# A change to a kernel

A Trainium2 kernel in raw Bass for eight cores. Each change is traced through the code before it is run; then its result is given, and at the end why.

## The inputs

From the reference program:

~~~python
kernel_name = 'mk_seq_preln_d1_jaxref_1024_ed2715'
def setup_inputs(seed: int = 0):
    np.random.seed(seed)
    _w = jnp.asarray
    def _L0_attn_setup():
        import jax, jax.numpy as jnp
        import numpy as np
        B, S, E, H = (2, 2048, 1024, 16)
        D = E // H
        key = jax.random.key(seed)
        ks = jax.random.split(key, 8)
        hidden_states = jax.random.normal(ks[0], (B, S, E), dtype=jnp.float32)
        Wq = jax.random.normal(ks[1], (E, E), dtype=jnp.float32) * 0.02
        Wk = jax.random.normal(ks[2], (E, E), dtype=jnp.float32) * 0.02
        Wv = jax.random.normal(ks[3], (E, E), dtype=jnp.float32) * 0.02
        bq = jnp.zeros((E,), jnp.float32)
        bk = jnp.zeros((E,), jnp.float32)
        bv = jnp.zeros((E,), jnp.float32)
        eye = jnp.eye(E, dtype=jnp.float32)
        Wfq = eye + jax.random.normal(ks[4], (E, E), dtype=jnp.float32) * 0.02
        Wfk = eye + jax.random.normal(ks[5], (E, E), dtype=jnp.float32) * 0.02
        bfq = jnp.zeros((E,), jnp.float32)
        bfk = jnp.zeros((E,), jnp.float32)
        return dict(hidden_states=hidden_states, Wq=Wq, bq=bq, Wk=Wk, bk=bk, Wv=Wv, bv=bv, Wfq=Wfq, bfq=bfq, Wfk=Wfk, bfk=bfk)
    _L0_attn_in = _L0_attn_setup()
    def _L0_ffn_setup():
        import jax, jax.numpy as jnp
        import numpy as np
        HIDDEN = 1024
        INNER = 4096
        def _weight_quant(w):
            scale = 1.0 / jnp.clip(jnp.mean(jnp.abs(w)), 1e-05)
            wq = jnp.clip(jnp.round(w * scale), -1.0, 1.0) / scale
            return w + jax.lax.stop_gradient(wq - w)
        def _act_quant(x):
            scale = 127.0 / jnp.clip(jnp.max(jnp.abs(x), axis=-1, keepdims=True), 1e-05)
            xq = jnp.clip(jnp.round(x * scale), -128.0, 127.0) / scale
            return x + jax.lax.stop_gradient(xq - x)
        def _bitlinear(x, w):
            return jnp.einsum('bsi,oi->bso', _act_quant(x), _weight_quant(w))
        key = jax.random.key(seed)
        k0, k1, k2, k3 = jax.random.split(key, 4)
        x = jax.random.normal(k0, (4, 2048, HIDDEN), dtype=jnp.float32)
        w_gate = jax.random.normal(k1, (INNER, HIDDEN), dtype=jnp.float32) / np.sqrt(HIDDEN)
        w_up = jax.random.normal(k2, (INNER, HIDDEN), dtype=jnp.float32) / np.sqrt(HIDDEN)
        w_down = jax.random.normal(k3, (HIDDEN, INNER), dtype=jnp.float32) / np.sqrt(INNER)
        return {'x': x, 'w_gate': w_gate, 'w_up': w_up, 'w_down': w_down}
    _L0_ffn_in = _L0_ffn_setup()
    _d = {
        "L0_attn_hidden_states": _L0_attn_in["hidden_states"],
        "L0_attn_Wq": _L0_attn_in["Wq"],
        "L0_attn_bq": _L0_attn_in["bq"],
        "L0_attn_Wk": _L0_attn_in["Wk"],
        "L0_attn_bk": _L0_attn_in["bk"],
        "L0_attn_Wv": _L0_attn_in["Wv"],
        "L0_attn_bv": _L0_attn_in["bv"],
        "L0_attn_Wfq": _L0_attn_in["Wfq"],
        "L0_attn_bfq": _L0_attn_in["bfq"],
        "L0_attn_Wfk": _L0_attn_in["Wfk"],
        "L0_attn_bfk": _L0_attn_in["bfk"],
        "L0_ffn_w_gate": _L0_ffn_in["w_gate"],
        "L0_ffn_w_up": _L0_ffn_in["w_up"],
        "L0_ffn_w_down": _L0_ffn_in["w_down"],
    }
    _x0 = _d["L0_attn_hidden_states"]
    _d["L0_attn_hidden_states"] = jax.random.normal(jax.random.fold_in(jax.random.key(seed), 1), (4, 4096, 1024), dtype=_x0.dtype)
    del _x0
    return _d
~~~

## The kernel

This version passes the check below. Parts that the changes do not touch are left out, as marked.

~~~python
import numpy as np
import ml_dtypes
import concourse.bass as bass
import concourse.mybir as mybir
from concourse.bass_utils import run_bass_kernel_spmd
from contextlib import ExitStack
F32 = mybir.dt.float32
F16 = mybir.dt.float16
BF16 = mybir.dt.bfloat16
I32 = mybir.dt.int32
F8 = mybir.dt.float8e4
AX = mybir.AxisListType.X
ALU = mybir.AluOpType
ACTF = mybir.ActivationFunctionType
bfd = ml_dtypes.bfloat16
D = 1024
CH = D // 128
DI = 4096
NPAIR = 8
PSTR = 130
EPS = 1e-5
TQ = 16
TKV = 32
NQ = TQ * 128
ROUND32 = 12582912.0
ROUND16 = 1536.0
DEFER = 5
NE = 8
NWST = 4
NWF = 3
NP1 = 10
LAG = 3
NXF = 6
class Token:
    def __init__(self, name):
        self.name = name
        self.sem = None
        self.val = None
class Program:
    COUNT = {"tensor": "cPE", "vector": "cDV", "scalar": "cAC",
             "gpsimd": "cGP"}
    def __init__(self):
        self.lists = {"tensor": [], "vector": [], "scalar": [], "sync": [],
                      "gpsimd": []}
        self.tokens = {}
        self.count = {}
    def at(self, *name):
        if name not in self.tokens:
            self.tokens[name] = Token(name)
        return self.tokens[name]
    def put(self, eng, fn, after=(), done=None, sem=None):
        by = 16 if sem else 1
        sem = sem or (self.COUNT[eng] if done else None)
        if sem:
            self.count[sem] = self.count.get(sem, 0) + by
        if done:
            tok = self.at(*done)
            assert tok.val is None, done
            tok.sem, tok.val = sem, self.count[sem]
        self.lists[eng].append((fn, tuple(a for a in after if a), sem, by))
    def run(self, eng, e, sems):
        seen = {}
        for fn, after, sem, by in self.lists[eng]:
            need = {}
            for tok in after:
                assert tok.val is not None, tok.name
                if tok.val > seen.get(tok.sem, 0):
                    need[tok.sem] = max(need.get(tok.sem, 0), tok.val)
            seen.update(need)
            need = list(need.items())
            for s, v in need[:-1]:
                e.wait_ge(sems[s], v)
            inst = fn(e)
            if need:
                inst.wait_op(sems[need[-1][0]], need[-1][1], "sem-ge")
            if sem:
                inst.then_inc(sems[sem], by)
def build_nc():
    nc = bass.Bass("TRN2", target_bir_lowering=False,
                   dynamic_dma_scratch_size=1024)
    P = Program()
    at = P.at
    def ext(name, shape, dt=F32):
        return nc.dram_tensor(name, shape, dt, kind="ExternalInput")
    x_own, x_oth = ext("x_own", [NQ, D]), ext("x_oth", [NQ, D])
    w_in = {n: ext(n, [D, D]) for n in ("wk", "wfkT", "wvT", "wq", "wfqT")}
    bk8, bq8 = ext("bk8", [128, CH]), ext("bq8", [128, CH])
    b_in = {n: ext(n, [D]) for n in ("bfk", "bfq", "bv")}
    wg_in, wu_in = ext("wgT", [D, DI]), ext("wuT", [D, DI])
    wd_in = ext("wdT", [DI, D])
    id_b, id_h = ext("id_b", [128, 128], BF16), ext("id_h", [128, 128], F16)
    y_out = nc.dram_tensor("y", [NQ, D], F32, kind="ExternalOutput")
    s_eq = nc.dram_tensor("s_eq", [TQ * D, 128], BF16, kind="Internal")
    s_hq = nc.dram_tensor("s_hq", [2 * DI, 128], BF16, kind="Internal")
    top = [1152]
    def region(size):
        top[0] += size
        assert top[0] <= 229344, top[0]
        return top[0] - size
    def sb(name, n, dt, off):
        return nc.alloc_sbuf_tensor_at(name, [128, n], dt, offset=off)
    rSM = region(4096)
    rWG, rWU, rWC = region(32768), region(32768), region(32768)
    rWV, rXR, rLG = region(16384), region(16384), region(8192)
    rXT, rXH, rVS = region(16384), region(6144), region(4160)
    rBB, rKV, rTM = region(8192), region(2112), region(4096)
    rBV, rEL, rWS = region(4096), region(2048), region(8192 * NWST)
    rHQ = region(4096)
    identb = sb("identb", 128, BF16, rSM)
    identh = sb("identh", 128, F16, rSM + 256)
    ones = sb("ones", 128, F32, rSM + 512)
    b8 = sb("b8", 2 * CH, F32, rSM + 1024)
    cst = sb("cst", 8, F32, rSM + 1088)
    absc = sb("absc", 48, F32, rSM + 1152)
    msum = sb("msum", 16, F32, rSM + 1344)
    bnst = sb("bnst", 4 * 12, F32, rSM + 1408)
    mv = sb("mv", 4 * 2, F32, rSM + 1600)
    rr = sb("rr", 4, F32, rSM + 1632)
    nm = sb("nm", 8, F32, rSM + 1664)
    zk = sb("zk", 2, F32, rSM + 1696)
    rz = sb("rz", 2, F32, rSM + 1728)
    ks = sb("ks", 8, F32, rSM + 1760)
    rden = sb("rden", 16, F32, rSM + 1792)
    bn2 = sb("bn2", 12, F32, rSM + 1856)
    mv2 = sb("mv2", 2, F32, rSM + 1920)
    l2 = sb("l2", 16, F32, rSM + 1952)
    hmx = sb("hmx", 8, F32, rSM + 2016)
    hsc = sb("hsc", 32, F32, rSM + 2176)
    nw = sb("nw", 2, F32, rSM + 2112)
    lnv = sb("lnv", 4, F32, rSM + 2144)
    wnat = sb("wnat", CH * D, BF16, rWG)
    wfT = sb("wfT", CH * D, BF16, rWG + 16384)
    wg8 = sb("wg8", CH * DI, F8, rWG)
    stage = sb("stage", 8 * D, F32, rWU)
    wu8 = sb("wu8", CH * DI, F8, rWU)
    wcq = sb("wcq", CH * D, BF16, rWC)
    wck = sb("wck", CH * D, BF16, rWC + 16384)
    wd8 = sb("wd8", 32 * D, F8, rWC)
    wv = sb("wv", CH * D, BF16, rWV)
    vra = sb("vra", 4 * D, F32, rWC)
    vrb = sb("vrb", 4 * D, F32, rWS)
    hmid = sb("hmid", DI, F32, rWV)
    xr = sb("xr", 4 * D, F32, rXR)
    lg = sb("lg", 2 * D, F32, rLG)
    hqs = sb("hqs", DI, BF16, rLG)
    xTs = [sb(f"xT{k}", D, BF16, o) for k, o in enumerate(
        [rXT, rXT + 2048, rXT + 4096, rXT + 6144, rXT + 8192, rXT + 10240,
         rHQ, rHQ + 2048])]
    eqs = [sb(f"eq{k}", D, BF16, o) for k, o in enumerate(
        [rHQ, rXT + 10240, rXT + 12288, rXT + 14336, rHQ + 2048])]
    NEQ = len(eqs)
    brep = sb("brep", 2 * CH * 128, BF16, rXT + 12288)
    silu = sb("silu", 2 * 512, F32, rXT + 8192)
    hqTa = sb("hqTa", DI, BF16, rXT)
    hqTb = sb("hqTb", DI, BF16, rBB)
    hqTc = sb("hqTc", 2 * D, BF16, rXT + 12288)
    hqTd = sb("hqTd", 2 * D, BF16, rHQ)
    xh = sb("xh", D, BF16, rXH)
    ek = sb("ek", 2 * D, BF16, rXH + 2048)
    aqT = sb("aqT", 2 * D, BF16, rXH)
    aq16 = sb("aq16", D, F16, rXH + 4096)
    vst = sb("vst", 2 * NPAIR * PSTR, BF16, rVS)
    eld = [sb("eld0", D, BF16, rEL), sb("eld1", D, BF16, rVS)]
    bkc = sb("bkc", D, F32, rBB)
    bqc = sb("bqc", D, F32, rBB + 4096)
    kvs = sb("kvs", NPAIR * PSTR, BF16, rKV)
    bvb = sb("bvb", D, F32, rBV)
    tmp = sb("tmp", D, F32, rTM)
    wst = sb("wst", NWST * 2048, F32, rWS)
    xr2 = sb("xr2", 2 * D, F32, rWS + 8192 * (NWST - 1))
    def hqT_at(t, c):
        if t % 3 < 2:
            b = (hqTa, hqTb)[t % 3]
        else:
            b, c = (hqTc, hqTd)[c // 16], c % 16
        return b, c * 128
    def xf(t, a=0, b=D):
        s = t % NXF
        r = xr if s < 4 else xr2
        s = s % 4
        return r[:, s * D + a:s * D + b]
    def xT_of(i):
        return xTs[i if i < NE else (i - NE) % 5]
    def vraw(i):
        return (vra if i < 4 else vrb)[:, (i % 4) * D:(i % 4 + 1) * D]
    sems = {}
    st = ExitStack()
    ps = st.enter_context(nc.psum_tensor("ps", [128, 4096], F32))
    AB = [ps[:, 0:1024], ps[:, 1024:2048]]
    G = [ps[:, 0:512], ps[:, 512:1024]]
    U = [ps[:, 1024:1536], ps[:, 1536:2048]]
    T = ps[:, 2048:2560]
    Tb, Th = T.bitcast(BF16), T.bitcast(F16)
    KB = [ps[:, 2560:3072], ps[:, 3072:3584], ps[:, 3584:4096]]
    def pe(fn, after=(), done=None):
        P.put("tensor", fn, after, done)
    def dv(fn, after=(), done=None):
        P.put("vector", fn, after, done)
    def ac(fn, after=(), done=None):
        P.put("scalar", fn, after, done)
    def gp(fn, after=(), done=None):
        P.put("gpsimd", fn, after, done)
    def sp(sem, out, in_, after=(), done=None):
        P.put("sync", lambda e: e.dma_start(out, in_), after, done, sem)
    def spt(sem, out, in_, after=(), done=None):
        P.put("sync", lambda e: e.dma_start(out, in_, transpose=True), after,
              done, sem)
    def acd(sem, out, in_, after=(), done=None):
        P.put("scalar", lambda e: e.dma_start(out, in_), after, done, sem)
    chunks = []
    wnat3 = wnat[...].rearrange("p (j d) -> p j d", d=D)
    def rows(name, j, dst):
        return (name, j, w_in[name].ap()[j * 128:(j + 1) * 128, :],
                lambda s: s, dst[:, j * D:(j + 1) * D])
    def block(b, h):
        return ("wk", 2 * b + h,
                w_in["wk"].ap()[h * 512:(h + 1) * 512,
                                b * 256:(b + 1) * 256]
                .rearrange("(j p) c -> p j c", p=128),
                lambda s: s.rearrange("p (j c) -> p j c", c=256),
                wnat3[:, 4 * h:4 * h + 4, b * 256:(b + 1) * 256])
    chunks += [rows("wvT", j, wv) for j in range(CH)]
    chunks += [rows("wfkT", j, wfT) for j in range(CH)]
    chunks += [block(b, h) for b in range(4) for h in range(2)]
    for j in range(CH):
        chunks += [rows("wq", j, wnat), rows("wfqT", j, wfT)]
    NV = 24
    chunk_id = {(c[0], c[1]): n for n, c in enumerate(chunks)}
    def cast_of(name, j):
        return at("cast", chunk_id[name, j])
    def slot_of(n):
        return stage[:, (n % 8) * D:(n % 8 + 1) * D]
    def load_chunk(n):
        name, j, src, view, _ = chunks[n]
        sp(f"dS{n % 8}", view(slot_of(n)), src,
           [at("cast", n - 8) if n >= 8 else None], ("chunk", n))
    def on_dve(n):
        return n >= 8 and (n % 2 == 0 if n < NV else n % 4 != 3)
    def cast_chunk(n, engs="va"):
        name, j, _, view, o_ = chunks[n]
        if ("v" if on_dve(n) else "a") not in engs:
            return
        i_ = view(slot_of(n))
        after = [at("chunk", n)]
        if n >= NV:
            after.append(at("BK"))
        if on_dve(n):
            dv(lambda e: e.tensor_copy(o_, i_), after, ("cast", n))
        else:
            ac(lambda e: e.activation(o_, i_, ACTF.Copy, bias=0.0, scale=1.0),
               after, ("cast", n))
    WI = [wg_in, wu_in, wd_in]
    def unit_src(w, u):
        if w < 2:
            c, h = u // 2, u % 2
            return WI[w].ap()[c * 128:(c + 1) * 128, h * 2048:(h + 1) * 2048]
        return wd_in.ap()[u * 256:(u + 1) * 256, :].rearrange(
            "(c p) i -> p c i", p=128)
    def unit_dst(w, u):
        return (wg8, wu8, wd8)[w][:, u * 2048:(u + 1) * 2048]
    units = [(1, w, u) for w in range(2) for u in range(16)]
    own = [(2, w, u) for w in range(2) for u in range(16)]
    for u in range(NP1):
        own[4 * u + 3:4 * u + 3] = [(1, 2, u)]
    units += own
    NA = len(units)
    units += [(1, 2, u) for u in range(NP1, 16)] + [(2, 2, u) for u in range(16)]
    unit_id = {k: n for n, k in enumerate(units)}
    cq_slot = {5 + m: m for m in range(9)}
    slot_len = [4 + (4 if i >= NE else 0) +
                (4 if i in cq_slot or TQ <= i < TKV - DEFER else 0)
                for i in range(TKV - 2)]
    slot_units = {i: [] for i in range(TKV)}
    for n in range(NA):
        want = sum(slot_len[:3]) + (n + 1) * sum(slot_len[3:]) / NA
        slot_units[next(i for i in range(TKV - 2) if sum(
            slot_len[:i + 1]) >= want - 1e-6)].append(n)
    unit_slot = {n: i for i, l in slot_units.items() for n in l}
    NB = len([n for n in range(NA) if unit_slot[n] < NE])
    wslot_of = [2 + n % 2 if n < NB else (n - NB) % NWST if n < NA else
                (n - NA) % NWF for n in range(len(units))]
    before = {}
    for n, s in enumerate(wslot_of):
        earlier = [m for m in range(n) if wslot_of[m] == s]
        before[n] = (at("unit", earlier[-1]) if earlier else
                     at("VE", 2 * s + 5) if s < 2 else None)
    last_x = max(m for m in range(len(units)) if wslot_of[m] == NWST - 1)
    def wslot(n):
        s = wslot_of[n]
        return wst[:, s * 2048:(s + 1) * 2048]
    def unit_load(n, put=None):
        ps_, w, u = units[n]
        dst = wslot(n)
        if w == 2:
            dst = dst.rearrange("p (c i) -> p c i", i=D)
        (put or sp)(f"dW{wslot_of[n]}", dst, unit_src(w, u), [before[n]],
                    ("wld", n))
    def unit_gp(n):
        ps_, w, u = units[n]
        if ps_ == 2:
            b = wslot(n)
            gp(lambda e: e.tensor_scalar(
                b, b, msum[:, 4 + w:5 + w], ROUND32, op0=ALU.mult,
                op1=ALU.add), [at("wld", n), at("scale", w)], ("usc", n))
    def unit_ac(n):
        ps_, w, u = units[n]
        b = wslot(n)
        if ps_ == 1:
            k = 16 * w + u
            ac(lambda e: e.activation(
                b, b, ACTF.Abs, bias=0.0, scale=1.0,
                accum_out=absc[:, k:k + 1]), [at("wld", n)], ("unit", n))
        else:
            o = unit_dst(w, u)
            after = [at("usc", n)]
            if w == 0 and u == 0:
                after += [at("CQ", 8)]
            if w == 1 and u == 0:
                after += [at("cast", len(chunks) - 1),
                          at("cast", len(chunks) - 2)]
            if w == 2 and u == 0:
                after += [at("Q", TQ - 1)]
            ac(lambda e: e.activation(
                o, b, ACTF.Sign, bias=cst[:, 1:2], scale=1.0,
                saturate=False), after, ("unit", n))
    def mean_dv1(w):
        dv(lambda e: e.reduce_sum(msum[:, w:w + 1],
                                  absc[:, 16 * w:16 * w + 16], axis=AX),
           [at("unit", unit_id[1, w, 15])], ("msum", w))
    def mean_pe(w, tfree):
        pe(lambda e: e.matmul(T[:, 0:1], ones[...], msum[:, w:w + 1],
                              start=True, stop=True),
           [at("msum", w), tfree], ("MN", w))
    def mean_dv2(w):
        dv(lambda e: e.tensor_scalar(
            msum[:, 12 + w:13 + w], T[:, 0:1], 1.0 / (D * DI), EPS,
            op0=ALU.mult, op1=ALU.max), [at("MN", w)], ("mean", w))
        dv(lambda e: e.reciprocal(msum[:, 4 + w:5 + w],
                                  msum[:, 12 + w:13 + w]),
           [at("mean", w)], ("scale", w))
        f = 1.0 / 127.0 if w < 2 else 1.0
        dv(lambda e: e.tensor_scalar(
            msum[:, 8 + w:9 + w], msum[:, 12 + w:13 + w], f, None,
            op0=ALU.mult), [at("mean", w)], ("deq", w))
    ffn_units = {}
    n1 = NA
    for t, at_oc in enumerate([(1, 2, 3, 4, 5, 6), (3, 4, 6, 7),
                               (2, 3, 4, 5, 6, 7), (2, 3, 4, 5, 6, 7)]):
        ffn_units[t] = {oc: n1 + k for k, oc in enumerate(at_oc)}
        n1 += len(at_oc)
    assert n1 == len(units)
    mean_at = {unit_slot[unit_id[1, w, 15]] + 1: w for w in range(2)}
    def xsrc(i):
        t, src = (i, x_oth) if i < TQ else (i - TQ, x_own)
        return src.ap()[t * 128:(t + 1) * 128, :]
    slot_q = {i: i - TQ for i in range(TQ, TKV - DEFER)}
    late_q = list(range(TQ - DEFER, TQ))
    item_no = [0]
    bank_free = [at("VR", 0), at("VR", 1)]
    item_bank = {}
    def item(key, lhs, rhs, after, done, freed, bank=None):
        b = item_no[0] % 2 if bank is None else bank
        item_no[0] += 1
        item_bank[key] = b
        for h in range(2):
            for c in range(CH):
                l_, r_ = lhs(c), rhs(c, h)
                pe(lambda e, h=h, c=c, l_=l_, r_=r_: e.matmul(
                    AB[b][:, 512 * h:512 * h + 512], l_, r_,
                    start=(c == 0), stop=(c == CH - 1)),
                   (list(after) + [bank_free[b]])
                   if h == 0 and c == 0 else (),
                   done if h == 1 and c == CH - 1 else None)
        bank_free[b] = freed
    def w_rhs(w):
        return lambda c, h: w[:, c * D + 512 * h:c * D + 512 * h + 512]
    def x_lhs(i):
        x = xT_of(i)
        return lambda c: x[:, c * 128:c * 128 + 128]
    def bank4(i):
        return ps[:, 1024 * i:1024 * i + 512].bitcast(BF16)
    def pe_xt4(i):
        for c in range(CH):
            pe(lambda e, c=c: e.transpose(
                bank4(i)[:, c * 128:(c + 1) * 128],
                xh[:, c * 128:(c + 1) * 128], identb[...]),
               [at("XH", i), at("ids")] if c == 0 else (),
               ("XT", i) if c == CH - 1 else None)
    def pe_v4(i, j):
        for h in range(2):
            pe(lambda e, h=h: e.matmul(
                ps[:, 1024 * i + 512 * h:1024 * i + 512 * h + 512],
                xT_of(i)[:, j * 128:j * 128 + 128],
                wv[:, j * D + 512 * h:j * D + 512 * h + 512],
                start=(j == 0), stop=(j == CH - 1)),
               [at("XTe", i), cast_of("wvT", j)] if h == 0 else (),
               ("V", i) if h == 1 and j == CH - 1 else None)
    x_in = [9.9, 12.9, 16.3, 21.1]
    w_in_at = [9.8, 11.4, 14.6, 16.2, 19.4, 21.0, 22.6, 24.2]
    order4 = [(x_in[i] - 1.4, i, -1) for i in range(4)]
    order4 += [(max(x_in[i], w_in_at[j]), i, j) for i in range(4)
               for j in range(CH)]
    for _, i, j in sorted(order4):
# ... lines 404 to 407 left out
    def brep_lhs(k):
        return lambda c: brep[:, k * D + c * 128:k * D + c * 128 + 128]
    t_free = [at("VR", 2)]
    def pe_xt(i):
        for c in range(CH):
            pe(lambda e, c=c: e.transpose(
                Tb[:, c * 128:(c + 1) * 128], xh[:, c * 128:(c + 1) * 128],
                identb[...]),
               [at("XH", i), at("ids"), t_free[0]] if c == 0 else (),
               ("XT", i) if c == CH - 1 else None)
        t_free[0] = at("XTe", i)
    def pe_kv(i):
        s = i % 2
        for pr in range(NPAIR):
            o = KB[pr // 3][:, PSTR * (pr % 3):PSTR * (pr % 3) + 129]
            pe(lambda e, pr=pr, o=o: e.matmul(
                o, ek[:, s * D + pr * 128:s * D + pr * 128 + 128],
                vst[:, s * 1040 + pr * PSTR:s * 1040 + pr * PSTR + 129],
                start=(i == 0 and pr % 3 == 0),
                stop=(i == TKV - 1 and pr in (2, 5, 7))),
               [at("VC", i), at("VR", 2), at("VR", 3)] if pr == 0 else (),
               ("KV", i) if pr == NPAIR - 1 else None)
    def pe_k(i):
        item(("K", i), x_lhs(i), w_rhs(wck),
             [at("XTe", i), at("CKe", 7), at("CKe", 6)], ("K", i),
             at("TK", i))
    def pe_v(i):
        item(("V", i), x_lhs(i), w_rhs(wv),
             [at("XTe", i)], ("V", i), at("VR" if i < NE else "VC", i))
    def pe_q(t, bank=None):
        item(("Q", t), x_lhs(TQ + t), w_rhs(wcq), [at("CQe", 7)], ("Q", t),
             at("TQ", t), bank)
    def pe_cq(m):
        if m < 8:
            item(("CQ", m), lambda c: wnat[:, c * D + m * 128:
                                           c * D + m * 128 + 128],
                 w_rhs(wfT), [cast_of("wq", 7), cast_of("wfqT", 7)],
                 ("CQ", m), at("CQe", m))
        else:
            item(("CQ", 8), brep_lhs(1), w_rhs(wfT), [at("brep", 1)],
                 ("CQ", 8), at("CQe", 8))
    pe_xt(4)
    for i in range(4, NE):
# ... lines 451 to 463 left out
    for i in range(TKV):
# ... lines 465 to 473 left out
        if i == TKV - 1:
            pe_q(late_q[0])
        elif i:
            pe_k(i + 1)
        pe_kv(i)
        if NE <= i + 2 < TKV:
            pe_xt(i + 2)
    pe_q(late_q[1])
    def pe_ctx(t, part, bank, free):
        prs = range(3 * part, min(3 * part + 3, NPAIR))
        for k, pr in enumerate(prs):
            pe(lambda e, k=k, pr=pr: e.matmul(
                bank[:, PSTR * k:PSTR * k + PSTR],
                eld[t % 2][:, pr * 128:pr * 128 + 128],
                kvs[:, pr * PSTR:pr * PSTR + PSTR],
                start=(k == 0), stop=(pr in (2, 5, 7))),
               [at("eld", t), at("kvs", 0), at("kvs", 2), free]
               if k == 0 else (),
               ("ctx", t, part) if pr in (2, 5, 7) else None)
    def pe_at(t):
        for c in range(CH):
            pe(lambda e, c=c: e.transpose(
                Th[:, c * 128:(c + 1) * 128], aq16[:, c * 128:(c + 1) * 128],
                identh[...]),
               [at("aq16", t), t_free[0]] if c == 0 else (),
               ("AT", t) if c == CH - 1 else None)
        t_free[0] = at("aqT", t)
    def pe_down(t, h):
        for c in range(32):
            b, o = hqT_at(t, c)
            pe(lambda e, c=c, b=b, o=o: e.matmul(
                KB[1 + h], b[:, o:o + 128],
                wd8[:, c * D + 512 * h:c * D + 512 * h + 512],
                start=(c == 0), stop=(c == 31)),
               [at("hqT", t, c // 16), at("unit", unit_id[2, 2, c // 2]),
                at("y", t - 1, h) if t else at("cm", LAG, 1 + h)],
               ("down", t, h) if c == 31 else None)
    for p in range(3):
        pe_ctx(0, p, KB[p], None)
    pe_q(late_q[2])
    pe_q(late_q[3], 0)
    pe_q(late_q[4], 1)
    pe_at(0)
    gfree = {0: [at("TQ", late_q[3])], 1: [at("TQ", late_q[3])]}
    ufree = {0: [at("TQ", late_q[4])], 1: [at("TQ", late_q[4])]}
    def pe_half(t, oc, out, w8, after, done):
        a = aqT[:, (t % 2) * D:(t % 2 + 1) * D]
        for c in range(CH):
            pe(lambda e, c=c: e.matmul(
                out, a[:, c * 128:c * 128 + 128],
                w8[:, c * DI + 512 * oc:c * DI + 512 * oc + 512],
                start=(c == 0), stop=(c == CH - 1)),
               after if c == 0 else (), done if c == CH - 1 else None)
    WL = unit_id[2, 1, 15]
    def ctx_bank(t, part):
        return KB[part] if t <= LAG else (KB[0], T, KB[0])[part]
    for t in range(TQ):
        for oc in range(8):
            b = oc % 2
            pe_half(t, oc, G[b], wg8,
                    gfree[b] + [at("aqT", t), at("unit", WL)], ("G", t, oc))
            pe_half(t, oc, U[b], wu8, ufree[b], ("U", t, oc))
            gfree[b], ufree[b] = [at("silu", t, oc)], [at("h", t, oc)]
            if t == 1 and oc == 2:
                mean_pe(2, t_free[0])
                t_free[0] = at("mean", 2)
            if t + 1 < TQ and oc == 0:
                pe_ctx(t + 1, 0, ctx_bank(t + 1, 0), at("cm", t, 2))
                if t + 1 <= LAG:
                    pe_ctx(t + 1, 1, KB[1], None)
                    pe_ctx(t + 1, 2, KB[2], None)
                else:
                    pe_ctx(t + 1, 1, T, t_free[0])
                    t_free[0] = at("cm", t + 1, 1)
            if LAG < t + 1 < TQ and oc == 1:
                pe_ctx(t + 1, 2, KB[0], at("cm", t + 1, 0))
            if t + 1 < TQ and oc == 6:
                pe_at(t + 1)
        if t >= LAG:
            pe_down(t - LAG, 0)
            pe_down(t - LAG, 1)
    for t in range(TQ - LAG, TQ):
        pe_down(t, 0)
        pe_down(t, 1)
    def load_x(i):
        s = i % 4
        sp(f"dX{s}", xr[:, s * D:(s + 1) * D], xsrc(i),
           [at("XH", i - 4) if i >= 4 else None], ("x", i))
    def load_bias(n, dst, done):
        sp("dC" + n, dst[...], b_in[n].ap().rearrange("(a d) -> a d", a=1)
           .broadcast_to([128, D]), (), done)
    sp("dC0", identb[...], id_b.ap())
    load_x(0)
    load_x(1)
    load_chunk(0)
    load_chunk(1)
    load_x(2)
    load_chunk(2)
    load_chunk(3)
    load_x(3)
    sp("dC0", identh[...], id_h.ap(), (), ("ids",))
    for n in range(4, 8):
        load_chunk(n)
    for i in range(4, NE):
        load_x(i)
    sp("dC2", b8[:, 0:CH], bk8.ap())
    sp("dC2", b8[:, CH:2 * CH], bq8.ap(), (), ("b8",))
    for n in range(8, NV):
        load_chunk(n)
# ... lines 583 to 585 left out
    def load_xf(t):
        if t < 4:
            free = at("XH", TKV - 4 + t)
        elif t < NXF:
            free = at("unit", last_x)
        else:
            free = at("yst", t - NXF)
        s = t % NXF
        sp(f"dX{s}" if s < 4 else f"dF{s}", xf(t), xsrc(TQ + t), [free],
           ("x2in", t))
    for i in range(TKV):
# ... lines 597 to 602 left out
        if 4 <= i < TKV - 4:
            load_x(i + 4)
        elif i >= TKV - 4:
            load_xf(i + 4 - TKV)
        for n in slot_units[i]:
            unit_load(n)
    def load_eld(t):
        free = (at("ctx", t - 2, 2) if t >= 2 else
                (at("KV", TKV - 1) if t == 1 else None))
        spt(f"dL{t % 2}", eld[t % 2][...], s_eq.ap()[t * D:(t + 1) * D, :],
            [at("eqs", t), free], ("eld", t))
    def store_y(t):
        sp(f"dY{t % NXF}", y_out.ap()[t * 128:(t + 1) * 128, :], xf(t),
           [at("y", t, 0), at("y", t, 1)], ("yst", t))
    def hq_out(t):
        for h in range(2):
            move_hq(t, h)
    def hq_back(t):
        for h in range(2):
            load_hq(t, h)
    def move_hq(t, h):
        r = s_hq.ap()[(t % 2) * DI + 2048 * h:(t % 2) * DI + 2048 * h + 2048, :]
        sp(f"dH{h}", r.rearrange("(c n) k -> n c k", n=128),
           hqs[:, 2048 * h:2048 * h + 2048].rearrange(
               "p (c k) -> p c k", k=128),
           [at("hq", t, 2 * h), at("hq", t, 2 * h + 1),
            at("hqT", t - 2, h) if t >= 2 else None], ("hst", t, h))
    def load_hq(t, h):
        r = s_hq.ap()[(t % 2) * DI + 2048 * h:(t % 2) * DI + 2048 * h + 2048, :]
        b, o = hqT_at(t, 16 * h)
        spt(f"dG{h}", b[:, o:o + 2048], r,
            [at("hst", t, h), at("down", t - 3, 1) if t >= 3 else None,
             at("Q", TQ - 1), at("EQ", TQ - 2)] +
            [at("eqs", TQ - 1 - k) for k in range(NEQ)], ("hqT", t, h))
    load_eld(0)
    for n in range(NA, NA + NWF):
        unit_load(n)
    load_eld(1)
# ... lines 641 to 658 left out
    def dv_stats(i):
        s = i % 4
        x = xr[:, s * D:(s + 1) * D]
        for h in range(2):
            dv(lambda e, h=h: e.bn_stats(
                bnst[:, s * 12 + 6 * h:s * 12 + 6 * h + 6],
                x[:, 512 * h:512 * h + 512]), [at("x", i)], ("bn", i, h))
        dv(lambda e: e.bn_aggr(mv[:, 2 * s:2 * s + 2],
                               bnst[:, s * 12:s * 12 + 12]),
           [at("bn", i, 0), at("bn", i, 1)], ("mv", i))
    def ac_r(i):
        s = i % 4
        ac(lambda e: e.activation(
            lnv[:, s:s + 1], mv[:, 2 * s + 1:2 * s + 2], ACTF.Ln,
            bias=cst[:, 0:1], scale=1.0), [at("mv", i), at("memset")],
           ("lnv", i))
        ac(lambda e: e.activation(
            rr[:, s:s + 1], lnv[:, s:s + 1], ACTF.Exp, bias=0.0,
            scale=-0.5), [at("lnv", i)], ("r", i))
    def dv_xh(i):
        s = i % 4
        dv(lambda e: e.tensor_scalar(
            xh[...], xr[:, s * D:(s + 1) * D], mv[:, 2 * s:2 * s + 1],
            rr[:, s:s + 1], op0=ALU.subtract, op1=ALU.mult),
           [at("r", i), at("XT", i - 1) if i else None], ("XH", i))
    def dv_xte(i):
        b = bank4(i) if i < 4 else Tb
        dv(lambda e: e.tensor_copy(xT_of(i)[...], b),
           [at("XT", i)], ("XTe", i))
    def dv_logits(key, o, bias, after, done):
        b = AB[item_bank[key]]
        dv(lambda e: e.tensor_tensor(o, b, bias[...], op=ALU.add),
           after, done)
    def dv_max(o, col, after, done):
        dv(lambda e: e.reduce_max(nm[:, col:col + 1], o, axis=AX,
                                  negate=True), after, done)
    def dv_tk(i):
        o = lg[:, 0:D]
        dv_logits(("K", i), o, bkc,
                  [at("K", i), at("BKe"), at("EK", i - 1) if i else None],
                  ("TK", i))
        dv_max(o, i % 2, [at("TK", i)], ("MK", i))
# ... lines 701 to 707 left out
    def dv_tq(t):
        o, free = lq_at[t]
        dv_logits(("Q", t), o, bqc, [at("Q", t), at("CQe", 8)] + free,
                  ("TQ", t))
    def dv_mq(t):
        dv_max(lq_at[t][0], 2 + t % 6,
               [at("TQ", t), at("EQ", t - 6) if t >= 6 else None],
               ("MQ", t))
    def dv_rz(i):
        s = i % 2
        dv(lambda e: e.reciprocal(rz[:, s:s + 1], zk[:, s:s + 1]),
           [at("EK", i)], ("rz", i))
    def dv_cqe(m):
        b = AB[item_bank[("CQ", m)]]
        if m < 8:
            dv(lambda e: e.tensor_copy(wcq[:, m * D:(m + 1) * D], b),
               [at("CQ", m), at("VE", m // 2)], ("CQe", m))
        else:
            dv(lambda e: e.tensor_tensor(bqc[...], bqc[...], b, op=ALU.add),
               [at("CQ", m), at("bfq")], ("CQe", m))
    def dv_brep(k):
        dv(lambda e: e.tensor_copy(
            brep[:, k * D:(k + 1) * D].rearrange("p (c m) -> p c m", m=128),
            b8[:, k * CH:(k + 1) * CH].rearrange("p (c m) -> p c m", m=1)
            .broadcast_to([128, CH, 128])), [at("b8")], ("brep", k))
    def evac(put, o, i_, after, done):
        if put == "v":
            dv(lambda e: e.tensor_copy(o, i_), after, done)
        else:
            ac(lambda e: e.activation(o, i_, ACTF.Copy, bias=0.0, scale=1.0),
               after, done)
    def v_raw(i):
        b = (ps[:, 1024 * i:1024 * i + 1024] if i < 4 else
             AB[item_bank[("V", i)]])
        evac("v" if i == 2 else "a", vraw(i), b, [at("V", i)], ("VR", i))
    def cke(m):
        evac("v" if m % 2 == 0 else "a", wck[:, m * D:(m + 1) * D],
             AB[item_bank[("CK", m)]], [at("CK", m)], ("CKe", m))
    def dv_in(i):
        dv_stats(i)
        ac_r(i)
        dv_xh(i)
# ... lines 750 to 788 left out
    dv(lambda e: e.tensor_tensor(bkc[...], bkc[...], AB[item_bank["BK"]],
                                 op=ALU.add),
       [at("BK"), at("bfk")], ("BKe",))
    dv_tk(0)
# ... lines 793 to 815 left out
    def kvs_evac(put, name):
        banks = (0,) if name == 0 else (1, 2)
        for b in banks:
# ... lines 819 to 822 left out
            for h in range(2):
# ... lines 824 to 826 left out
                put(kv[p0:p0 + 64, :, 128 + h:129 + h],
                    pv[p0:p0 + 64, :, 128:129],
                    ("kvs", b) if h and b in (0, 2) else None)
    kvs_evac(lambda o, i_, done: dv(
        lambda e: e.tensor_copy(o, i_), [at("KV", TKV - 1)], done), 0)
    dv_mq(late_q[0])
    dv_tq(late_q[1])
    def dv_ctx(t, part, bank):
# ... lines 835 to 842 left out
        dv(lambda e: e.tensor_tensor(
# ... lines 844 to 847 left out
           [at("rden", t, part)], ("cm", t, part))
        dv(lambda e: e.tensor_tensor(x2, x2, o, op=ALU.add),
           [at("cm", t, part), at("xb", t)], ("x2", t, part))
    def rsqrt(y, t):
        v, q = nw[:, 0:1], nw[:, 1:2]
        dv(lambda e: e.tensor_scalar(v, mv2[:, 1:2], EPS, None, op0=ALU.add),
           [at("mv2", t)], ("nw", t, 0))
        dv(lambda e: e.tensor_scalar(
            q.bitcast(I32), v.bitcast(I32), 1, None,
            op0=ALU.logical_shift_right), [at("nw", t, 0)], ("nw", t, 1))
        dv(lambda e: e.tensor_scalar(
            y.bitcast(I32), q.bitcast(I32), -1.0, float(0x5f3759df),
            op0=ALU.mult, op1=ALU.add), [at("nw", t, 1)], ("nw", t, 2))
        for k in range(3):
            dv(lambda e: e.scalar_tensor_tensor(
                q, y, v, y, op0=ALU.mult, op1=ALU.mult),
               [at("nw", t, 3 * k + 2)], ("nw", t, 3 * k + 3))
            dv(lambda e: e.tensor_scalar(
                q, q, -0.5, 1.5, op0=ALU.mult, op1=ALU.add),
               [at("nw", t, 3 * k + 3)], ("nw", t, 3 * k + 4))
            dv(lambda e: e.tensor_tensor(y, y, q, op=ALU.mult),
               [at("nw", t, 3 * k + 4)],
               ("nw", t, 3 * k + 5) if k < 2 else ("r2", t))
    def dv_ln2a(t):
        x2 = xf(t)
        xall = [at("x2", t, p) for p in range(3)]
        for h in range(2):
            dv(lambda e, h=h: e.bn_stats(
                bn2[:, 6 * h:6 * h + 6], x2[:, 512 * h:512 * h + 512]),
               xall, ("bn2", t, h))
        dv(lambda e: e.bn_aggr(mv2[...], bn2[...]),
           [at("bn2", t, 0), at("bn2", t, 1)], ("mv2", t))
        dv(lambda e: e.tensor_scalar(
            tmp[...], x2, mv2[:, 0:1], None, op0=ALU.subtract),
           [at("mv2", t), at("aq16", t - 1) if t else None], ("xc", t))
    def dv_ln2b(t):
        if t:
            s = 8 * (t % 2)
            rsqrt(l2[:, s:s + 1], t)
    def dv_ln2c(t):
        s = 8 * (t % 2)
        dv(lambda e: e.tensor_reduce(
            l2[:, s + 1:s + 2], tmp[...], axis=AX, op=ALU.max,
            apply_absolute_value=True), [at("xc", t)], ("mx2", t))
        dv(lambda e: e.tensor_scalar(
            l2[:, s + 2:s + 3], l2[:, s + 1:s + 2], l2[:, s:s + 1], EPS,
            op0=ALU.mult, op1=ALU.max), [at("mx2", t), at("r2", t)],
           ("mxr", t))
        dv(lambda e: e.reciprocal(l2[:, s + 3:s + 4], l2[:, s + 2:s + 3]),
# ... lines 897 to 905 left out
    def ac_aq(t):
        s = 8 * (t % 2)
        ac(lambda e: e.activation(
            aq16[...], tmp[...], ACTF.Copy, bias=ROUND16,
            scale=l2[:, s + 4:s + 5]),
           [at("f2", t), at("AT", t - 1) if t else None], ("aq16", t))
    def dv_aqt(t):
        s = t % 2
        dv(lambda e: e.tensor_scalar(
            aqT[:, s * D:(s + 1) * D], Th, -ROUND16, None, op0=ALU.add),
           [at("AT", t)], ("aqT", t))
    for p in range(3):
# ... lines 918 to 928 left out
    def dv_y(t, h):
        x2 = xf(t, 512 * h, 512 * h + 512)
        if h == 0:
            d = 8 * (t % 4)
            dv(lambda e: e.tensor_scalar(
                hsc[:, d + 3:d + 4], hsc[:, d + 1:d + 2], msum[:, 10:11],
                None, op0=ALU.mult), [at("hc", t), at("deq", 2)],
               ("dsc", t))
        dv(lambda e: e.scalar_tensor_tensor(
            x2, KB[1 + h], hsc[:, 8 * (t % 4) + 3:8 * (t % 4) + 4], x2,
            op0=ALU.mult, op1=ALU.add),
           [at("down", t, h), at("dsc", t)], ("y", t, h))
    def dv_h(t, oc):
# ... lines 942 to 950 left out
        if oc % 2:
            dv(lambda e: e.tensor_reduce(
                hmx[:, s2 + k:s2 + k + 1], hmid[:, D * k:D * k + D],
                axis=AX, op=ALU.max, apply_absolute_value=True),
               [at("h", t, oc), at("h", t, oc - 1)], ("hmx", t, k))
    def dv_hscale(t):
        s, s2 = 8 * (t % 4), 4 * (t % 2)
        dv(lambda e: e.tensor_reduce(hsc[:, s:s + 1], hmx[:, s2:s2 + 4],
                                     axis=AX, op=ALU.max),
           [at("hmx", t, 3)], ("hm", t))
        dv(lambda e: e.tensor_scalar(
            hsc[:, s + 1:s + 2], hsc[:, s:s + 1], EPS, 1.0 / 127.0,
            op0=ALU.max, op1=ALU.mult), [at("hm", t)], ("hc", t))
        dv(lambda e: e.reciprocal(hsc[:, s + 2:s + 3], hsc[:, s + 1:s + 2]),
           [at("hc", t)], ("hs", t))
    for t in range(TQ):
        for oc in range(8):
            dv_h(t, oc)
            if t == 1 and oc == 1:
                mean_dv1(2)
                mean_dv2(2)
# ... lines 972 to 992 left out
    def ac_ek(i):
        ac(lambda e: e.activation(
            ek[:, (i % 2) * D:(i % 2 + 1) * D], lg[:, 0:D], ACTF.Exp,
            bias=nm[:, i % 2:i % 2 + 1], scale=1.0,
            accum_out=zk[:, i % 2:i % 2 + 1]),
           [at("MK", i), at("KV", i - 2) if i >= 2 else None], ("EK", i))
    def ac_ve(i):
        s = i % 2
        b = vraw(i) if i < NE else AB[item_bank[("V", i)]]
        ac(lambda e: e.activation(
            vst[:, s * 1040:(s + 1) * 1040]
            .rearrange("p (c k) -> p c k", k=PSTR)[:, :, 0:128],
            b.rearrange("p (c k) -> p c k", k=128), ACTF.Copy, bias=0.0,
            scale=rz[:, s:s + 1]),
           [at("VR" if i < NE else "V", i), at("rz", i),
            at("KV", i - 2) if i >= 2 else None],
           ("VE", i))
        ac(lambda e: e.activation(
            vst[:, s * 1040:(s + 1) * 1040]
            .rearrange("p (c k) -> p c k", k=PSTR)[:, :, 128:129],
            rz[:, s:s + 1].rearrange("p (c k) -> p c k", c=1)
            .broadcast_to([128, NPAIR, 1]), ACTF.Copy, bias=0.0, scale=1.0),
           (), ("VC", i))
    def ac_eq(t):
        k = t % NEQ
        ac(lambda e: e.activation(
            eqs[k][...], lq_at[t][0], ACTF.Exp,
            bias=nm[:, 2 + t % 6:3 + t % 6], scale=1.0),
           [at("MQ", t), at("eqs", t - NEQ) if t >= NEQ else at("CQ", 8)],
           ("EQ", t))
        acd(f"dE{k}", s_eq.ap()[t * D:(t + 1) * D, :].rearrange(
            "(c n) k -> n c k", n=128),
            eqs[k][...].rearrange("p (c k) -> p c k", k=128),
            [at("EQ", t)], ("eqs", t))
# ... lines 1027 to 1044 left out
    kvs_evac(lambda o, i_, done: ac(
        lambda e: e.activation(o, i_, ACTF.Copy, bias=0.0, scale=1.0),
        [at("KV", TKV - 1), at("memset")], done), 2)
    ac_eq(late_q[0])
    ac(lambda e: e.activation(lnv[:, 0:1], mv2[:, 1:2], ACTF.Ln,
                              bias=cst[:, 0:1], scale=1.0),
       [at("mv2", 0)], ("lnv2",))
    ac(lambda e: e.activation(l2[:, 0:1], lnv[:, 0:1], ACTF.Exp, bias=0.0,
                              scale=-0.5), [at("lnv2")], ("r2", 0))
    ac_aq(0)
    for t in late_q[1:]:
        ac_eq(t)
    def ac_silu(t, oc):
        s = 8 * (t % 2)
        ac(lambda e: e.activation(
            silu[:, (oc % 2) * 512:(oc % 2) * 512 + 512], G[oc % 2],
            ACTF.Silu, bias=0.0, scale=l2[:, s + 5:s + 6]),
           [at("G", t, oc), at("sgu", t, 0),
            at("h", t, oc - 2) if oc >= 2 else
            at("h", t - 1, oc + 6) if t else
            (at("eqs", late_q[0]) if oc else at("Q", late_q[2]))],
           ("silu", t, oc))
    def ac_hq(t, g):
        ac(lambda e: e.activation(
            hqs[:, g * D:(g + 1) * D], hmid[:, g * D:(g + 1) * D],
            ACTF.Copy, bias=-ROUND32, scale=1.0),
           [at("hr", t, g)] + ([at("hst", t - 1, g // 2)] if t else
                               [at("EQ", TQ - 4), at("EQ", TQ - 2)]),
           ("hq", t, g))
    for t in range(TQ):
        us = ffn_units.get(t, {})
        early = 0 < t <= LAG
        for oc in range(8):
            if early and oc < 2:
                ac_hq(t - 1, 2 * oc)
                if oc == 0:
# ... lines 1081 to 1085 left out
            else:
                ac_silu(t, oc)
            if t + 1 < TQ and oc == 5:
                ac_aq(t + 1)
            if oc in us:
                unit_ac(us[oc])
                if us[oc] + NWF < len(units):
                    unit_load(us[oc] + NWF, acd)
        if t >= LAG:
            for g in range(4):
                ac_hq(t, g)
    def gp_xb(t):
        gp(lambda e: e.tensor_tensor(xf(t), xf(t), bvb[...], op=ALU.add),
           [at("x2in", t), at("biases")], ("xb", t))
    def gp_hr(t, g):
        o = hmid[:, g * D:(g + 1) * D]
        k = 8 * (t % 4) + 2
        gp(lambda e: e.tensor_scalar(
            o, o, hsc[:, k:k + 1], ROUND32, op0=ALU.mult, op1=ALU.add),
           [at("hs", t)], ("hr", t, g))
    for i in range(TKV):
# ... lines 1107 to 1121 left out
    for n in names:
        sems[n] = st.enter_context(nc.semaphore(n))
# ... lines 1124 to 1129 left out
    st.close()
    return nc
def _layouts(inputs):
    def f32(n):
        return np.asarray(inputs[n], np.float32)
    hs = f32("L0_attn_hidden_states")
    B, S, _ = hs.shape
# ... lines 1137 to 1155 left out
    for c in range(2 * B):
# ... lines 1157 to 1159 left out
        m["x_oth"] = np.ascontiguousarray(hs[b, (1 - h) * half:(2 - h) * half])
        maps.append(m)
    return maps
def kernel(**inputs):
    nc = build_nc()
    res = run_bass_kernel_spmd(nc, _layouts(inputs), core_ids=list(range(8)))
    B, S, E = inputs["L0_attn_hidden_states"].shape
    out = np.empty((B, S, E), np.float32)
    half = S // 2
    for c in range(2 * B):
        b, h = c // 2, c % 2
        out[b, h * half:(h + 1) * half] = res.results[c]["y"]
    return out
~~~

## The check

Each version is built for the chip and then run in the instruction-level simulator with its race detector on. The run must end, and the outputs must be finite and agree with the reference within bounds. A version can fail by a data race, a semaphore race, a deadlock, NaN or inf, wrong values, a read of memory that it has not written, or a refusal by the build. The simulator fills memory that was never written with NaN and refuses most reads of bytes that still belong to an earlier tile. The race detector takes semaphore waits and drains, with what follows from them, as order. Queue order serves between TensorE's matmuls and transposes, except in the row-tile case below; on another engine it does not order a compute instruction's write after an earlier compute instruction's read, whatever the distance. It also counts as data races, when nothing orders them, two engines on one PSUM bank and 32-partition quadrant, reads included; two matmuls from different row tiles of one tiling mode into one bank and quadrant; and two Pool instructions in which different Q7 cores both read or both write the same 16 partitions, the cores being counted from each operand's start partition. A wait on an engine's compute instruction covers its earlier compute instructions. Most reads of SBUF or PSUM bytes last written under another tensor's name are refused, padding included.

## Change 1, to the kernel above

~~~diff
--- before.py
+++ after.py
@@ -29,6 +29,7 @@
 NWST = 4
 NWF = 3
 NP1 = 10
+NRET = 3
 LAG = 3
 NXF = 6
 class Token:
@@ -99,13 +100,14 @@
         return top[0] - size
     def sb(name, n, dt, off):
         return nc.alloc_sbuf_tensor_at(name, [128, n], dt, offset=off)
-    rSM = region(4096)
+    rSM = region(4352)
     rWG, rWU, rWC = region(32768), region(32768), region(32768)
     rWV, rXR, rLG = region(16384), region(16384), region(8192)
     rXT, rXH, rVS = region(16384), region(6144), region(4160)
     rBB, rKV, rTM = region(8192), region(2112), region(4096)
     rBV, rEL, rWS = region(4096), region(2048), region(8192 * NWST)
     rHQ = region(4096)
+    rJK = rSM + 2304
     identb = sb("identb", 128, BF16, rSM)
     identh = sb("identh", 128, F16, rSM + 256)
     ones = sb("ones", 128, F32, rSM + 512)
@@ -167,6 +169,8 @@
     bvb = sb("bvb", D, F32, rBV)
     tmp = sb("tmp", D, F32, rTM)
     wst = sb("wst", NWST * 2048, F32, rWS)
+    keep = [sb("keep0", 4 * 2048, F32, rWG), sb("keep1", 4 * 2048, F32, rWU)]
+    junk = sb("junk", 2048, F8, rJK)
     xr2 = sb("xr2", 2 * D, F32, rWS + 8192 * (NWST - 1))
     def hqT_at(t, c):
         if t % 3 < 2:
@@ -258,8 +262,9 @@
             "(c p) i -> p c i", p=128)
     def unit_dst(w, u):
         return (wg8, wu8, wd8)[w][:, u * 2048:(u + 1) * 2048]
-    units = [(1, w, u) for w in range(2) for u in range(16)]
-    own = [(2, w, u) for w in range(2) for u in range(16)]
+    units = [(1, w, u) for w in (1, 0) for u in range(16)]
+    kept = list(range(16 - NRET, 16))
+    own = [(2, w, u) for w in (1, 0) for u in kept + list(range(16 - NRET))]
     for u in range(NP1):
         own[4 * u + 3:4 * u + 3] = [(1, 2, u)]
     units += own
@@ -277,22 +282,42 @@
             slot_len[:i + 1]) >= want - 1e-6)].append(n)
     unit_slot = {n: i for i, l in slot_units.items() for n in l}
     NB = len([n for n in range(NA) if unit_slot[n] < NE])
-    wslot_of = [2 + n % 2 if n < NB else (n - NB) % NWST if n < NA else
-                (n - NA) % NWF for n in range(len(units))]
+    wslot_of, k = [], 0
+    for n, (ps_, w, u) in enumerate(units):
+        if w < 2 and u in kept:
+            wslot_of.append(None)
+        elif n < NB:
+            wslot_of.append(2 + n % 2)
+        else:
+            if n == NA:
+                k = 0
+            wslot_of.append(k % (NWST if n < NA else NWF))
+            k += 1
     before = {}
     for n, s in enumerate(wslot_of):
+        if s is None:
+            continue
         earlier = [m for m in range(n) if wslot_of[m] == s]
         before[n] = (at("unit", earlier[-1]) if earlier else
                      at("VE", 2 * s + 5) if s < 2 else None)
     last_x = max(m for m in range(len(units)) if wslot_of[m] == NWST - 1)
     def wslot(n):
         s = wslot_of[n]
+        if s is None:
+            k = units[n][2] - 16 + NRET
+            return keep[units[n][1]][:, k * 2048:(k + 1) * 2048]
         return wst[:, s * 2048:(s + 1) * 2048]
+    ready = {0: [at("CQ", 8)], 1: [at("cast", len(chunks) - 1),
+                                   at("cast", len(chunks) - 2)]}
     def unit_load(n, put=None):
         ps_, w, u = units[n]
         dst = wslot(n)
         if w == 2:
             dst = dst.rearrange("p (c i) -> p c i", i=D)
+        if wslot_of[n] is None:
+            if ps_ == 1:
+                sp(f"dR{w}", dst, unit_src(w, u), ready[w], ("wld", n))
+            return
         (put or sp)(f"dW{wslot_of[n]}", dst, unit_src(w, u), [before[n]],
                     ("wld", n))
     def unit_gp(n):
@@ -301,23 +326,24 @@
             b = wslot(n)
             gp(lambda e: e.tensor_scalar(
                 b, b, msum[:, 4 + w:5 + w], ROUND32, op0=ALU.mult,
-                op1=ALU.add), [at("wld", n), at("scale", w)], ("usc", n))
+                op1=ALU.add),
+                [at("unit", unit_id[1, w, u]) if wslot_of[n] is None else
+                 at("wld", n), at("scale", w)], ("usc", n))
     def unit_ac(n):
         ps_, w, u = units[n]
         b = wslot(n)
         if ps_ == 1:
             k = 16 * w + u
+            o = junk[...] if wslot_of[n] is None else b
             ac(lambda e: e.activation(
-                b, b, ACTF.Abs, bias=0.0, scale=1.0,
-                accum_out=absc[:, k:k + 1]), [at("wld", n)], ("unit", n))
+                o, b, ACTF.Abs, bias=0.0, scale=1.0,
+                accum_out=absc[:, k:k + 1], saturate=False),
+               [at("wld", n)], ("unit", n))
         else:
             o = unit_dst(w, u)
             after = [at("usc", n)]
-            if w == 0 and u == 0:
-                after += [at("CQ", 8)]
-            if w == 1 and u == 0:
-                after += [at("cast", len(chunks) - 1),
-                          at("cast", len(chunks) - 2)]
+            if w < 2 and u == 16 - NRET:
+                after += ready[w]
             if w == 2 and u == 0:
                 after += [at("Q", TQ - 1)]
             ac(lambda e: e.activation(
@@ -524,7 +550,7 @@
                 w8[:, c * DI + 512 * oc:c * DI + 512 * oc + 512],
                 start=(c == 0), stop=(c == CH - 1)),
                after if c == 0 else (), done if c == CH - 1 else None)
-    WL = unit_id[2, 1, 15]
+    WL = max(unit_id[2, w, u] for w in range(2) for u in range(16))
     def ctx_bank(t, part):
         return KB[part] if t <= LAG else (KB[0], T, KB[0])[part]
     for t in range(TQ):
~~~

### Trace

1. The diff, hunk by hunk.
- `NRET = 3`: new constant.
- `rSM` grows 4096 to 4352; later regions shift by 256 bytes.
- `rJK = rSM + 2304`.
- `keep0` (fp32, 32768 B at `rWG`), `keep1` (at `rWU`), `junk` (F8, 2048 B at `rJK`).
- `units`: w order becomes (1, 0); pass 2 takes u = 13, 14, 15 first.
- `wslot_of`: kept units get `None`; the slot counter skips them; `before` omits them.
- `wslot` maps kept units to `keep[w]` slices 0 to 2; new `ready`; `unit_load` loads kept units once, on semaphore `dR{w}`.
- `unit_gp`: kept units wait on their pass-1 `unit` token.
- `unit_ac`: pass-1 kept units write `junk`; `saturate=False` added; `ready[w]` moves to u = 13.
- `WL` becomes the last pass-2 gate/up unit.

2. Does the space fit? Sum in bytes: 1152 + 4352 = 5504; + 98304 = 103808; + 16384 + 16384 + 8192 = 144768; + 16384 + 6144 + 4160 = 171456; + 8192 + 2112 + 4096 = 185856; + 4096 + 2048 + 32768 = 224768; + 4096 = 228864. The limit is 229344, leaving 480 bytes. `junk` spans rSM+2304 to rSM+4352; `hsc` ends at 2176 + 128 = 2304. No overlap.

3. Unit numbering. Pass 1: n = 0..15 are (1,1,u), n = 16..31 are (1,0,u). Kept loads are n = 13, 14, 15 on `dR1` and n = 29, 30, 31 on `dR0`. `own` has 32 + 10 = 42 entries, so NA = 74. The names list for semaphores is left out (lines 1107 to 1121).

4. Slot placement. `slot_len`: i = 0..4 give 4; 5..7 give 8; 8..13 give 12; 14, 15 give 8; 16..26 give 12; 27..29 give 8. Cumulative: 4, 8, 12, 16, 20, 28, 36, 44, 56, 68, 80, 92, 104, 116, 124, 132, and so on to 288. `sum(slot_len[3:])` = 276, so want = 12 + 3.7297(n+1).
- n = 7: 41.8, slot 7; n = 8: 45.6, slot 8. NB = 8.
- n = 13: 64.2; n = 14: 67.9; both slot 9. n = 15: 71.7, slot 10.
- n = 27: 116.4; n = 28: 120.2; n = 29: 123.9; slot 14. n = 30: 127.6; n = 31: 131.4; slot 15.
Thus two kept loads share one slot for each weight: n = 13 and 14, n = 30 and 31.

5. The `dR1` counts. The load is `sp(f"dR{w}", dst, unit_src(w, u), ready[w], ("wld", n))`. In `put`, `by = 16` and `tok.val = self.count[sem]`, so wld 13 = 16, wld 14 = 32, wld 15 = 48. All three carry the same `after`, `ready[1]`, two cast tokens. In `run`, earlier waits of the sync loop have already taken `seen` past both, so loads 14 and 15 get no wait from them.
Is load 14 ordered after completion of load 13, or after the reader's wait? The sync loop runs `for n in slot_units[i]: unit_load(n)`. Slot 9 holds n = 11 (56.8), 12 (60.5), 13, 14. Loads 13 and 14 are issued back to back with nothing between them. The reader is `[at("wld", n)]` in `unit_ac`: ScalarE waits `dR1 >= 16` and then reads `keep1[:, 0:2048]`.

6. Can different increments meet that wait? The Trainium skill, "DMA: Bandwidth & Descriptors", states that each of up to 16 engines posts its own +1, that HWDGE completion is not FIFO per issuing engine, and warns that with two DMAs in flight on one semaphore the later one's early completions can fill the count before the first has landed. It asks for one semaphore per in-flight slot. Both loads are [128, 2048] fp32 and use all 16 engines. `dR1 >= 16` can be reached by, say, 10 increments from load 13 and 6 from load 14. No line holds load 14 back until ScalarE has passed its wait. The `dW` slots avoid this through `before[n] = at("unit", earlier[-1])`, which makes the next load wait for the previous consumer; kept units skip `before` by `continue`. The `dC0` pair shares a semaphore but only the final count 32 is a token. Here the intermediate 16 is a token and is waited on. The wait is ambiguous by construction, on every schedule.

7. `dR0`. Load 29 ends slot 14; loads 30 and 31 are back to back in slot 15. Between 29 and 30 stand `load_x(19)`, waiting on `XH 15`, and lines left out (597 to 602). Whatever those give, `dR0 >= 32` for unit 30 has load 31 in flight unordered. This is the same fault, later than step 6.

8. Does `ready[1]` deadlock the sync queue at slot 9? It needs casts 38 and 39 (40 chunks), hence chunk loads 38 and 39, placed in left-out lines 583 to 585 or 597 to 602. `pe_cq(0)` at slot 5 already needs `cast_of("wqT"…)`; corrected from the code: `cast_of("wq", 7)` and `cast_of("wfqT", 7)`, which are chunks 38 and 39. These casts precede CQ 0, so they come well before slot 9. For `ready[0]`, CQ 8 sits at slot 13 (`5 + 8`) and load 29 at slot 14, so its inputs are issued earlier on the sync queue. No cycle appears in the printed lines.

9. Overwrites of `stage` and `wnat`/`wfT`. `keep1` bytes 0..24575 cover stage slots 0 to 5. Cast 38 runs on VectorE (38 % 4 = 2), cast 39 on ScalarE (39 % 4 = 3); each is the last cast on its engine if issued in order, and a wait covers earlier instructions. `keep0` waits CQ 8, the last TensorE reader of `wfT` and after the readers of `wnat`. Both writes are ordered.

10. `junk`. Units 13, 14, 15, 29, 30, 31 all write `junk` on ScalarE, each waiting only on `wld`. Between 13 and 14 no printed wait orders the two writes; the interleaving is left out (lines 1027 to 1044). A write-after-write report is possible, but it comes at unit 14, after the wait of unit 13 on `dR1`. `junk` is never read.

11. Pass 2 aliasing. Kept units write `wu8` bytes 26624..32767 (u = 13..15), outside the used `keep1` bytes 0..24575. Later u = 0 writes bytes 0..2047, over keep slice 0, which ScalarE's Sign read as (2,1,13) four own-entries earlier. Own order: (2,1,13), (2,1,14), (2,1,15), (1,2,0), (2,1,0). (2,1,0) waits `usc`, whose load waits `before`, a unit such as (1,0,10), earlier than (2,1,13). The printed waits do not order this write after that read, so a data race is possible there, at n = 36, far later than slot 9. `unit_gp` in-place on `keep` waits on `("unit", (1,w,u))`, which orders it after the Abs read.

12. `WL`. The last pass-2 unit is (2,0,12), n = 73, on ScalarE; the wait covers every earlier Sign write. `mean_at` follows `unit_id`, giving w = 1 at slot 11 and w = 0 at slot 16, before first use at n = 32 (135.1, slot 16) for w = 1.

13. Weighing. The build should accept the kernel: space fits, operands are ordinary. The first certain fault is the wait `dR1 >= 16` for unit 13 with loads 13 and 14 in flight on one semaphore, at slot 9. It may show as a data race on `keep1` if the detector reports the read instead, and the `junk` and `wu8` hazards follow later. The forecast is a semaphore race.

Verdict before the run: it fails with a semaphore race (chance of passing: 6 in 100).

### Result

The version failed with a semaphore race.

~~~text
SemaphoreRace: Activation (I-6982) waits for semaphore $123 dR1 >= 16, which can be met by SP (I-7823) (incremented it to 16) and also by SP (I-7826) (incremented it to 48): on hardware the wait may pass after either.
~~~

## Trying a fix

Steps 5 to 7 found it: `dR1 >= 16` is unit 13's wait, I-7823 its load, and I-7826, reaching 48, unit 15's. Each kept load needs its own semaphore, `dR0`'s included. Steps 10 and 11 leave `junk` writes and Sign over `keep` unordered; ScalarE waits supply that order.

~~~diff
--- before.py
+++ after.py
@@ -317,5 +317,5 @@
         if wslot_of[n] is None:
             if ps_ == 1:
-                sp(f"dR{w}", dst, unit_src(w, u), ready[w], ("wld", n))
+                sp(f"dR{w}_{u}", dst, unit_src(w, u), ready[w], ("wld", n))
             return
         (put or sp)(f"dW{wslot_of[n]}", dst, unit_src(w, u), [before[n]],
@@ -339,8 +339,12 @@
                 o, b, ACTF.Abs, bias=0.0, scale=1.0,
                 accum_out=absc[:, k:k + 1], saturate=False),
-               [at("wld", n)], ("unit", n))
+               [at("wld", n)] +
+               ([at("unit", n - 1)] if wslot_of[n] is None else []),
+               ("unit", n))
         else:
             o = unit_dst(w, u)
             after = [at("usc", n)]
+            if w < 2 and u == 0:
+                after += [at("unit", unit_id[2, w, 15])]
             if w < 2 and u == 16 - NRET:
                 after += ready[w]
~~~

Each kept semaphore now receives one load and ends at 16, so no other increment can meet its wait. The added waits name earlier ScalarE units, likely emitted in unit order, so they should close no cycle. They order `junk` and the bytes under `keep`. Six names replace two; the left-out `names` list accepted `dR1` unchanged, so it is likely derived from the program. A fault in left-out interleaving remains the main risk. Chance of passing: 85 in 100.

The patched version passed the check.

The pass confirms that a semaphore for each kept load ends the report, and that the added waits close no cycle. For the `dR` fault it is a cure; the change stays whole. The try states the orders for `junk` and for Sign over `keep` as missing, yet both turn on left-out interleaving, so their need is unproven. `dR0` is mended too. The patched version was not run on a chip.

## Why change 1 failed

For a wait for at least a count of DMA increments, an increment that it did not count is safe only when it is ordered after the wait, or after the increments that the wait counted. The Trainium skill, "DMA: Bandwidth & Descriptors", gives the chip side: a later DMA's completions can fill the count before the earlier DMA has landed, so stale bytes of `keep1` could be summed into `absc`. Before the change, `before[n]` held each `dW` load that reuses a slot until that slot's previous consumer had finished.

The trace in hindsight. Steps 5 and 6 decided it. The message names the increment by the u = 15 load in slot 10, where step 6 followed the u = 14 load; the cause is the same. Step 11's numbers hold: `own` has (2,1,13) at index 0 and (2,1,0) at index 4, and n = 36 has counter 19, slot 3, so its `before` is n = 26, which is (1,0,10). Steps 8, 10 and 11 rested in part on left-out lines. The patched version adds waits for the hazards of steps 10 and 11.

To carry over. When a change puts several DMAs on one semaphore and a reader waits on an intermediate count, check that each later DMA is ordered after that wait or after the completion of the DMAs that the wait counts, or that each in-flight DMA has its own semaphore.
